# A change to a kernel

A Trainium2 kernel in raw Bass. Each change is traced through the code before it is run; then its result is given, and at the end why.

## The inputs

The reference program's inputs, by name, type and shape:

~~~text
L0_attn_x: float32 [16, 256, 128]
L0_attn_Wq: float32 [128, 128]
L0_attn_bq: float32 [128]
L0_attn_Wk: float32 [128, 32]
L0_attn_bk: float32 [32]
L0_attn_Wv: float32 [128, 32]
L0_attn_bv: float32 [32]
L0_attn_Wo: float32 [128, 128]
L0_attn_bo: float32 [128]
L0_attn_g1: float32 [128]
L0_attn_b1: float32 [128]
L0_attn_Wf1: float32 [128, 512]
L0_attn_bf1: float32 [512]
L0_attn_Wf2: float32 [512, 128]
L0_attn_bf2: float32 [128]
L0_attn_g2: float32 [128]
L0_attn_b2: float32 [128]
L0_ffn_gate_w: float32 [8, 128]
L0_ffn_w1: float32 [8, 448, 128]
L0_ffn_w2: float32 [8, 128, 448]
L0_ffn_w3: float32 [8, 448, 128]
~~~

## The kernel

This version passes the check below. Parts that the changes do not touch are left out, as marked.

~~~python
from contextlib import ExitStack
import numpy as np
import concourse.bass as bass
from concourse import mybir
P = 128
B, T, D = 16, 256, 128
NTOK = B * T
NT = NTOK // P
TPB = T // P
NH, NKV, HD = 16, 4, 8
G = NH // NKV
WIN = 32
NBLK = T // WIN
KW = 2 * WIN
UNITS = NBLK // 2
assert 2 * G * KW == 512 and UNITS == G
DFF = 512
FC = DFF // P
E, FE = 8, 448
EC = 4
ESTRIDE = EC * P
FULL = 3 * P
REST = FE - FULL
WIDE = 7 * P
assert FULL + 2 * REST + FULL == WIDE
LEAD = 7
TILES = 9
EARLY = LEAD + 1
MSTEPS = B - 1 - LEAD
SLOT_TILES = TILES * MSTEPS
assert SLOT_TILES >= (2 * NTOK + E * (P - 1)) // P
EPS = 1e-5
JITTER2 = 0.02
GROUPS_A = NT // 4
assert GROUPS_A == 1 + LEAD
QKV = (NH + 2 * NKV) * HD
VW = NKV * HD + NKV
XW = D + 2
NO_PAIR = 1e6
NEG = -1e30
def layer(nc, x, wqkv, bqkv, wo, bo, g1, b1, g2, b2, wf1, bf1, wf2, bf2, gate, w13, w2,
          ident, cosf, sinf, maskadd, qmask, vmask, tri, rev, tilegrid, slotgrid, xs, ys, out):
    F32, F32R, BF16, I32 = mybir.dt.float32, mybir.dt.float32r, mybir.dt.bfloat16, mybir.dt.int32
    ALU, ACT, AX = mybir.AluOpType, mybir.ActivationFunctionType, mybir.AxisListType
    ds = bass.ds
    ctx = ExitStack()
    with ctx:
        def sb(name, shape, dt=F32):
            return ctx.enter_context(nc.sbuf_tensor(name, shape, dt))[:]
        def sem(name):
            return ctx.enter_context(nc.semaphore(name))
# ... lines 52 to 64 left out
        cols_sb = sb("cols_sb", [P, 4 + FC])
        ident_sb = sb("ident_sb", [P, P])
        identb_sb = sb("identb_sb", [P, P], BF16)
        maskb_sb = sb("maskb_sb", [P, NBLK * KW], BF16)
        cos_sb = sb("cos_sb", [P, TPB * 160])
        sin_sb = sb("sin_sb", [P, TPB * 160])
        qmask_sb = sb("qmask_sb", [P, NKV])
        vmask_sb = sb("vmask_sb", [P, VW])
# ... lines 73 to 106 left out
        mult = sb("mult", [P, NT, 2])
# ... lines 108 to 118 left out
        kT = sb("kT", [P, 2, G, WIN + T])
        qbd = sb("qbd", [P, 2, NBLK, NKV, WIN])
        vt = sb("vt", [P, T])
        vbd = sb("vbd", [P, 2, NBLK + 1, VW])
        rmax = sb("rmax", [P, UNITS, 2, G])
        S = sb("S", [P, UNITS, 512])
        past = S.rearrange("p u c -> p (u c)")[:, 0:SLOT_TILES * 7]
        pT = sb("pT", [P, 2 * NBLK, G, WIN])
        rsum = sb("rsum", [P, NBLK, NKV])
        on = sb("on", [P, T])
        outT = sb("outT", [P, T])
# ... lines 130 to 145 left out
        bank = [ctx.enter_context(nc.psum_tensor(f"bank{i}", [P, 512], F32))[:] for i in range(8)]
        vp_bank, turn_bank = bank[2], bank[3]
# ... lines 148 to 150 left out
        mask_in, gate_in = sem("mask_in"), sem("gate_in")
        zeros_set, pool_consts, consts_set = sem("zeros_set"), sem("pool_consts"), sem("consts_set")
        xs_zeroed = sem("xs_zeroed")
        stats_a, aggr_a, rstd_a, var_a = sem("stats_a"), sem("aggr_a"), sem("rstd_a"), sem("var_a")
# ... lines 155 to 159 left out
        route_chain, route_exp, ranks_psum, pairs_ready = (sem("route_chain"), sem("route_exp"),
                                                           sem("ranks_psum"), sem("pairs_ready"))
# ... lines 162 to 164 left out
        rope_parts, rope_ready, heads_psum, kT_ready, qbd_ready = (sem("rope_parts"), sem("rope_ready"),
                                                                   sem("heads_psum"), sem("kT_ready"), sem("qbd_ready"))
        rope_parts_dve, rope_ready_dve = sem("rope_parts_dve"), sem("rope_ready_dve")
        vt_ready, vbd_ready, scores_psum, rowmax_ready, shifted = (sem("vt_ready"), sem("vbd_ready"),
                                                                   sem("scores_psum"), sem("rowmax_ready"), sem("shifted"))
        exp_ready, pT_ready, pv_psum, rsum_ready, pv_normed = (sem("exp_ready"), sem("pT_ready"), sem("pv_psum"),
                                                               sem("rsum_ready"), sem("pv_normed"))
        outT_ready, wo_psum, x1_ready, stats_2, aggr_2, var_2, rstd_2 = (
# ... lines 173 to 182 left out
        first_added, second_added, stored = sem("first_added"), sem("second_added"), sem("stored")
        g1c, b1c, g2c, b2c = (cols_sb[:, i:i + 1] for i in range(4))
        N_SMALL = 18
        spare_column = {s: i for i, s in enumerate(("aggr_a", "stats_a", "x1_ready", "stats_2",
                                                    "y_ready", "bo_added"))}
        def spare_of(name):
            return spare_sb[:, spare_column[name]:spare_column[name] + 1]
        def wait_apart_dve(name, semaphore, value):
            nc.vector.wait_ge(semaphore, value)
            nc.vector.memset(spare_of(name), 0.0)
        def wait_apart_pool(name, semaphore, value):
            nc.gpsimd.wait_ge(semaphore, value)
            return nc.gpsimd.tensor_tensor(spare_of(name), eps_sb[:, 0:1], eps_sb[:, 0:1], ALU.add)
        def bc(ap, shape):
            return ap.broadcast_to(shape)
        def exists(b):
            return not isinstance(b, int) or 0 <= b < B
        def is_last(k):
            return isinstance(k, int) and k == B - 1
        def after_last(k):
            return isinstance(k, int) and k == B
        def within(j):
            return not isinstance(j, int) or j < SLOT_TILES
        def some(n):
            return not isinstance(n, int) or n > 0
        def early(b):
            return isinstance(b, int) and b < EARLY
        def rope_count(b):
            return (rope_ready_dve, b + 1) if early(b) else (rope_ready, b + 1 - EARLY)
        def add_bias(ops, eng, b):
            eng.wait_ge(qkv_scaled, b + 1)
            if some(b):
                eng.wait_ge(heads_psum, b)
            rows = ds(b * TPB, TPB)
            ops.tensor_tensor(qkb, qkv_sb[:, rows, 0:160],
                              bc(bqkv_sb[:, 0:160].rearrange("p (a c) -> p a c", a=1), [P, TPB, 160]), ALU.add)
            ops.tensor_tensor(vb, bc(qkv_sb[:, rows, 160:QKV].rearrange("p t (a c) -> p t a c", a=1), [P, TPB, G, 32]),
                              bc(bqkv_sb[:, 160:QKV].rearrange("p (a b c) -> p a b c", a=1, b=1), [P, TPB, G, 32]),
                              ALU.add).then_inc(qkv_biased, 1)
# ... lines 222 to 294 left out
        def _(pool):
            nc.gpsimd.memset(blank_sb[:, :, 0:D], 0.0)
            nc.gpsimd.memset(blank_sb[:, :, D:D + 1], NO_PAIR)
            nc.gpsimd.memset(blank_sb[:, :, D + 1:XW], -1.0).then_inc(zeros_set, 1)
            nc.gpsimd.memset(inter[:, :, FULL:ESTRIDE], 0.0).then_inc(inter_cleared, 1)
            nc.gpsimd.memset(eps_sb, EPS)
            nc.gpsimd.memset(nhalf_sb, -0.5).then_inc(pool_consts, 1)
            pool.wait_ge(pool_consts, 1)
            def rstd_of_x(g):
# ... lines 304 to 327 left out
            def scatter(g, tiles):
                for t in (4 * g + i for i in tiles):
                    for c in range(2):
                        nc.gpsimd.indirect_dma_start(
                            xs, bass.IndirectOffsetOnAxis(ap=slot[:, t, c:c + 1], axis=0),
                            xn_sb[:, t, :], None).then_inc(scattered[g], 16)
            def scatter_y(m, i):
                if some(TILES * m + i):
                    pool.wait_ge(y_waited, TILES * m + i)
                pool.wait_ge(pair_ready, TILES * m + i + 1)
                wait_apart_pool("y_ready", y_ready, TILES * m + i + 1).then_inc(y_waited, 1)
                nc.gpsimd.indirect_dma_start(
                    ys, bass.IndirectOffsetOnAxis(ap=pair[:, i % 3:i % 3 + 1], axis=0), ysb[:, i % 3, :], None,
                    bounds_check=2 * NTOK - 1, oob_is_err=False).then_inc(y_stored[i % 3], 16)
# ... lines 342 to 344 left out
                    wait_apart_pool("bo_added", bo_added, b)
                nc.gpsimd.tensor_tensor(xn_sb[:, rows, 0:D], xn_sb[:, rows, 0:D],
                                        bc(bo_sb.rearrange("p (a d) -> p a d", a=1), [P, TPB, D]), ALU.add).then_inc(bo_added, 1)
            def step(k, m=None, group=None):
                def tiles(some_of):
                    for i in some_of if m is not None else ():
                        scatter_y(m, i)
                if some(0 if m is None else m):
                    tiles((-1,))
                if group is not None:
                    scatter(group, (0, 1))
                tiles((0,))
                if exists(k - 3):
                    rstd2_of(k - 3)
                if group is not None:
                    scatter(group, (2, 3))
                tiles((1,))
                if exists(k + 2) and not early(k + 2):
                    add_bias(nc.gpsimd, pool, k + 2)
                    rotate(nc.gpsimd, pool, k + 2)
                tiles((2, 3, 4, 5, 6, 7))
                if exists(k - 1):
                    if isinstance(k, int) and k <= LEAD:
                        pool.wait_ge(scattered[(k - 1) // 2], 8 * 16)
                    add_bo(k - 1)
            pool.wait_ge(slots_ready, 1)
            pool.wait_ge(xs_zeroed, 16 * ((SLOT_TILES + 7) // 8))
            scatter(0, range(4))
            pool.wait_ge(bias_ready, 1)
            for k in range(LEAD):
                step(k, group=k + 1)
            step(LEAD, 0)
            with pool.Fori(1, MSTEPS - 3) as m:
                step(m + LEAD, m)
            for m in range(MSTEPS - 3, MSTEPS):
                step(m + LEAD, m)
            scatter_y(MSTEPS, -1)
            def resid(i):
                group = slice(4 * i, 4 * i + 4)
                nc.gpsimd.tensor_tensor(x_sb[:, group, :], x_sb[:, group, :],
                                        bc(bf2_sb.rearrange("p (a d) -> p a d", a=1), [P, 4, D]), ALU.add).then_inc(resid_part, 1)
                pool.wait_ge(x1_ready, 2 * i + 2)
                pool.wait_ge(resid_part, i + 1)
                nc.gpsimd.tensor_tensor(x_sb[:, group, :], x_sb[:, group, :], xn_sb[:, group, 0:D], ALU.add).then_inc(resid_ready, 1)
            resid(0)
            resid(1)
            step(B - 1)
            resid(2)
            step(B)
            resid(3)
            step(B + 1)
            step(B + 2)
            for i in range(4, GROUPS_A):
                resid(i)
        @block.vector
        def _(dve):
# ... lines 401 to 484 left out
            nc.vector.tensor_scalar(dist, dist, 0.0, None, ALU.max).then_inc(dist_ready, 1)
            dve.wait_ge(gate_in, 64)
            nc.vector.tensor_copy(identb_sb, ident_sb)
            for p in range(2):
                last = nc.vector.tensor_copy(
                    vbd[:, p, 1:NBLK + 1, NKV * HD:VW],
                    bc(vmask_sb[:, NKV * HD:VW].rearrange("p (a c) -> p a c", a=1), [P, NBLK, NKV]))
# ... lines 492 to 514 left out
                    vbd[:, p, 1:NBLK + 1, 0:NKV * HD], vt.rearrange("p (n c) -> p n c", n=NBLK),
                    bc(vmask_sb[:, 0:NKV * HD].rearrange("p (a c) -> p a c", a=1), [P, NBLK, NKV * HD]),
                    ALU.mult).then_inc(vbd_ready, 1)
            def shift(b, u):
                dve.wait_ge(scores_psum, UNITS * b + u + 1)
                for n in range(2):
                    src = bank[u % 2][:, n * 256:(n + 1) * 256].rearrange("p (h g k) -> p g h k", h=2, k=WIN)
                    last = nc.vector.tensor_reduce(rmax[:, u, n, :], src, AX.XY, ALU.max)
                last.then_inc(rowmax_ready, 1)
                dve.wait_ge(rowmax_ready, UNITS * b + u + 1)
                if some(b):
                    dve.wait_ge(pT_ready, UNITS * b + u - (UNITS - 1))
                for n in range(2):
                    shape = [P, 2, G, WIN]
                    last = nc.vector.tensor_tensor(
                        S[:, u, n * 256:(n + 1) * 256].rearrange("p (h g k) -> p h g k", h=2, k=WIN),
                        bank[u % 2][:, n * 256:(n + 1) * 256].rearrange("p (h g k) -> p h g k", h=2, k=WIN),
                        bc(rmax[:, u, n, :].rearrange("p (a g b) -> p a g b", a=1, b=1), shape), ALU.subtract)
                last.then_inc(shifted, 1)
            def weights_T(b, u):
                dve.wait_ge(exp_ready, b + 1)
                if some(b):
                    dve.wait_ge(pv_psum, b)
                nc.vector.transpose(pT[:, 4 * u:4 * u + 4].rearrange("p n g q -> p (n g q)"), S[:, u, :]).then_inc(pT_ready, 1)
            def norm(b):
                dve.wait_ge(pv_psum, b + 1)
                pv = turn_bank[:, 0:NBLK * VW].rearrange("p (n c) -> p n c", c=VW)
                nc.vector.reciprocal(rsum, pv[:, :, NKV * HD:VW]).then_inc(rsum_ready, 1)
                dve.wait_ge(rsum_ready, b + 1)
                nc.vector.tensor_tensor(
                    on.rearrange("p (n h d) -> p n h d", h=NKV, d=HD),
                    pv[:, :, 0:NKV * HD].rearrange("p n (h d) -> p n h d", d=HD),
                    bc(rsum.rearrange("p n (h a) -> p n h a", a=1), [P, NBLK, NKV, HD]), ALU.mult).then_inc(pv_normed, 1)
                dve.wait_ge(pv_normed, b + 1)
                nc.vector.transpose(outT, on).then_inc(outT_ready, 1)
# ... lines 550 to 573 left out
            def take_xsT(m, i, p):
                j = TILES * m + i
                dve.wait_ge(xsT_psum, j + 1)
                if some(j - 1):
                    dve.wait_ge(h3_psum, j - 1)
                nc.vector.tensor_copy(xsT[:, p, :], y_bank[:, D:D + P]).then_inc(xsT_ready, 1)
# ... lines 580 to 593 left out
            def add_experts(i):
                dve.wait_ge(resid_ready, i + 1)
                if i == 0:
                    dve.wait_ge(ff_added, i + 1)
                dve.wait_ge(pairs_in[i % 4], 16 * (i // 4 + 1))
                for c in range(2):
                    for t in range(4 * i, 4 * i + 4):
                        last = nc.vector.scalar_tensor_tensor(
                            x_sb[:, t, :], yrow[:, i % 4, t % 4, c * D:(c + 1) * D], mult[:, t, c:c + 1],
                            x_sb[:, t, :], ALU.mult, ALU.add)
                    last.then_inc((first_added, second_added)[c], 1)
                    dve.wait_ge((first_added, second_added)[c], i + 1)
# ... lines 606 to 611 left out
            def step(k, p, m=None):
                def tile_split(i):
                    if m is not None and within(TILES * m + i):
                        take_xsT(m, i, (p + LEAD + i) % 2)
                def tile_gated(i):
                    if m is not None:
                        gated(m, i, (p + LEAD + i) % 2)
                tile_split(1)
                tile_gated(0)
                if exists(k - 1):
                    weights_T(k - 1, 0)
                if exists(k):
                    shift(k, 0)
                tile_split(2)
                tile_gated(1)
                if exists(k - 1):
                    weights_T(k - 1, 1)
                if exists(k):
                    values(k, p)
                if exists(k + 1):
                    values_T(k + 1)
                tile_split(3)
                tile_gated(2)
                if exists(k):
                    shift(k, 1)
                if exists(k - 1):
                    weights_T(k - 1, 2)
                tile_split(4)
                tile_gated(3)
                if exists(k - 3):
                    h2_of(k - 3)
                if exists(k):
                    shift(k, 2)
                if exists(k - 1):
                    weights_T(k - 1, 3)
                tile_split(5)
                tile_gated(4)
                if exists(k):
                    shift(k, 3)
                if after_last(k):
                    add_experts(0)
                    add_experts(1)
                tile_split(6)
                tile_gated(5)
                if exists(k + 2) and early(k + 2):
                    add_bias(nc.vector, dve, k + 2)
                    rotate(nc.vector, dve, k + 2)
                tile_split(7)
                tile_gated(6)
                tile_split(8)
                tile_gated(7)
                if exists(k - 2):
                    residual(k - 2)
                tile_split(9)
                tile_gated(8)
                if exists(k - 1):
                    norm(k - 1)
            dve.wait_ge(consts_set, 2)
            for k in range(LEAD):
                step(k, k % 2)
            take_xsT(0, 0, 0)
            step(LEAD, LEAD % 2, 0)
# ... lines 674 to 691 left out
        def _(act):
            act.dma_start(ident_sb, ident).then_inc(gate_in, 16)
            act.dma_start(wqkv_sb, wqkv).then_inc(gate_in, 16)
            act.dma_start(cols_sb[:, 0:1], g1).then_inc(gate_in, 16)
            act.dma_start(wg_sb[:, QKV:QKV + E], gate).then_inc(gate_in, 16)
            act.dma_start(maskb_sb, maskadd).then_inc(mask_in, 16)
            act.wait_ge(gate_in, 64)
            nc.scalar.activation(wg_sb[:, 0:QKV], wqkv_sb, ACT.Copy, scale=g1c).then_inc(wqkv_scaled, 1)
            def take_xnT(g):
                act.wait_ge(xnT_psum, g + 1)
                if some(g - 1):
                    act.wait_ge(qkv_psum, g - 1)
                nc.scalar.activation(xnT[:, g % 2, :], bank[g % 2], ACT.Copy).then_inc(xnT_ready, 1)
# ... lines 705 to 729 left out
            def take_keys(b, p):
                act.wait_ge(heads_psum, b + 1)
                if some(b - 1):
                    act.wait_ge(scores_psum, G * (b - 1))
                for g in range(G):
                    rows = slice(g * 32, (g + 1) * 32)
                    last = nc.scalar.activation(kT[rows, p, g, WIN:WIN + T], turn_bank[rows, T:2 * T], ACT.Copy)
                last.then_inc(kT_ready, 1)
            def take_queries(b, p):
                for h in range(NKV):
                    last = nc.scalar.activation(qbd[:, p, :, h, :], turn_bank[:, 0:T].rearrange("p (n q) -> p n q", q=WIN),
                                                ACT.Copy, scale=qmask_sb[:, h:h + 1])
                last.then_inc(qbd_ready, 1)
            def exps(b):
                act.wait_ge(shifted, UNITS * b + UNITS)
                nc.scalar.activation(S, S, ACT.Exp).then_inc(exp_ready, 1)
            def silu(m, i, p):
                j = TILES * m + i
                act.wait_ge(h1_psum, j + 1)
                if some(j - 1):
                    act.wait_ge(inter_ready, j - 1)
                nc.scalar.activation(act1[REST:P, p, FULL:ESTRIDE], h1_bank[0:REST, FULL:ESTRIDE], ACT.Silu)
                nc.scalar.activation(act1[:, p, 0:FULL], h1_bank[:, 0:FULL], ACT.Silu).then_inc(silu_ready, 1)
            def take_y(m, i):
                act.wait_ge(y_psum, TILES * m + i + 1)
                if some(TILES // 3 * m + i // 3):
                    act.wait_ge(y_stored[i % 3], 16 * (TILES // 3 * m + i // 3))
                nc.scalar.activation(ysb[:, i % 3, :], y_bank[:, 0:D], ACT.Copy).then_inc(y_ready, 1)
# ... lines 758 to 764 left out
            def step(k, p, m=None):
                def gates(i):
                    if is_last(k) and i in (0, 1, 3, 5):
                        gelu((0, 1, 3, 5).index(i))
                    if m is not None:
                        silu(m, i, (p + LEAD + i) % 2)
                def products(i):
                    if m is not None and some(TILES * m + i + 1):
                        take_y(m, i)
                gates(0)
                products(-1)
                gates(1)
                products(0)
                if exists(k + 1):
                    take_keys(k + 1, 1 - p)
                gates(2)
                products(1)
                if exists(k + 1):
                    take_queries(k + 1, 1 - p)
                gates(3)
                products(2)
                gates(4)
                products(3)
                if exists(k - 3):
                    take_h2T(k - 3)
                gates(5)
                products(4)
                gates(6)
                if exists(k):
                    exps(k)
                products(5)
                gates(7)
                products(6)
                gates(8)
                products(7)
# ... lines 800 to 816 left out
        def _(pe):
# ... lines 818 to 856 left out
                    nc.tensor.transpose(turn_bank[:, T + t * P:T + (t + 1) * P], kr[:, t].rearrange("p g c -> p (g c)"), ident_sb)
                    last = nc.tensor.transpose(vp_bank[:, cols], vb[:, t].rearrange("p g c -> p (g c)"), ident_sb)
                last.then_inc(heads_psum, 1)
            def scores(b, p, u):
                if u == 0:
                    pe.wait_ge(qbd_ready, b + 1)
                    pe.wait_ge(kT_ready, b + 1)
                if some(UNITS * b + u - 1):
                    pe.wait_ge(shifted, UNITS * b + u - 1)
                nc.tensor.matmul(bank[u % 2], identb_sb,
                                 bc(maskb_sb[:, 4 * u * WIN:(4 * u + 4) * WIN].rearrange("p (h a k) -> p h a k", a=1, k=WIN),
                                    [P, 4, G, WIN]), start=True, stop=False)
                for i in range(2):
                    n = 2 * u + i
                    last = nc.tensor.matmul(
                        bank[u % 2][:, i * 256:(i + 1) * 256], qbd[:, p, n].rearrange("p h q -> p (h q)"),
                        kT[:, p, :, n * WIN:n * WIN + KW].rearrange("p g (h k) -> p h g k", k=WIN), start=False, stop=(i == 1))
                last.then_inc(scores_psum, 1)
            def transpose_h2(b):
                pe.wait_ge(h2_ready, b + 1)
                if some(b):
                    pe.wait_ge(h2T_ready, b)
                for t in range(TPB):
                    last = nc.tensor.transpose(turn_bank[:, t * P:(t + 1) * P], h2[:, t, :], ident_sb)
                last.then_inc(h2T_psum, 1)
            def attend(b, p, quarter, h2T_out):
                if quarter == 0:
                    pe.wait_ge(pT_ready, UNITS * b + UNITS)
                    pe.wait_ge(vbd_ready, b + 1)
                    if some(h2T_out):
                        pe.wait_ge(h2T_ready, h2T_out)
                for n in range(quarter * NBLK // 4, (quarter + 1) * NBLK // 4):
                    for i in range(2):
                        last = nc.tensor.matmul(turn_bank[:, n * VW:(n + 1) * VW],
                                                pT[:, 2 * n + i].rearrange("p g q -> p (g q)"),
                                                vbd[:, p, n + i, :], start=(i == 0), stop=(i == 1))
                if quarter == 3:
                    last.then_inc(pv_psum, 1)
            def project(b, vt_out):
# ... lines 896 to 964 left out
            def step(k, p, m=None):
                def tile_up(i):
                    if is_last(k):
                        last_step_part(i)
                    if m is not None and i > 0 and within(TILES * m + i):
                        up_products(m, i, (p + LEAD + i) % 2)
                        if within(TILES * m + i + 1):
                            transpose_xs(m, i + 1)
                    if m is not None:
                        if i == 0 and some(m):
                            expert[-1] = expert_of(TILES * m - 1)
                        if 0 < i < TILES:
                            expert[i] = expert_of(TILES * m + i)
                def tile_down(i):
                    if m is not None and i == 0:
                        expert[0] = expert_of(TILES * m)
                    if m is not None and some(TILES * m + i + 1):
                        down_product(m, i, (p + LEAD + i) % 2, TILES * m + i + 3 if within(TILES * m + i + 2) else SLOT_TILES,
                                     expert[i])
                expert = {}
                tile_up(0)
                if exists(k):
                    scores(k, p, 0)
                tile_down(-1)
                tile_up(1)
                if exists(k + 1):
                    heads(k + 1)
                tile_down(0)
                tile_up(2)
                if exists(k):
                    scores(k, p, 1)
                tile_down(1)
                tile_up(3)
                if exists(k):
                    scores(k, p, 2)
                tile_down(2)
                tile_up(4)
                if exists(k):
                    scores(k, p, 3)
                if exists(k + 1):
                    pe.wait_ge(kT_ready, k + 2)
                    pe.wait_ge(qbd_ready, k + 2)
# ... lines 1007 to 1032 left out
                tile_down(7)
                if m is not None:
                    tile_up(TILES)
            pe.wait_ge(mask_in, 16)
            heads(0)
            pe.wait_ge(kT_ready, 1)
            pe.wait_ge(qbd_ready, 1)
# ... lines 1040 to 1063 left out
def constants():
    f32 = np.float32
    p = np.arange(P)
    half = HD // 2
# ... lines 1068 to 1070 left out
    c, s = np.cos(freqs).astype(f32), np.sin(freqs).astype(f32)
    cosf = np.tile(np.concatenate([c, c], 1), (1, 20)).reshape(TPB, P, 160).transpose(1, 0, 2).reshape(P, -1)
    sinf = np.tile(np.concatenate([-s, s], 1), (1, 20)).reshape(TPB, P, 160).transpose(1, 0, 2).reshape(P, -1)
    q, k = (p % WIN)[:, None], np.arange(KW)[None, :]
    valid = (k - WIN <= q) & (k > q)
    allowed = np.repeat(valid[:, None, :], NBLK, 1)
    allowed[:, 0, :WIN] = False
    maskadd = np.where(allowed, 0.0, NEG).reshape(P, -1).astype(f32)
    qmask = np.where((p // HD % NKV)[:, None] == np.arange(NKV), 1.0 / np.sqrt(f32(HD)), 0.0).astype(f32)
    col = np.concatenate([np.repeat(np.arange(NKV), HD), np.arange(NKV)])
    vmask = ((p // WIN)[:, None] == col).astype(f32)
    tri = (p[:, None] < p[None, :]).astype(f32)
    rev = np.broadcast_to(E - np.arange(E), (P, E)).astype(f32)
    grid = np.broadcast_to(P * np.arange(SLOT_TILES)[:, None], (P, SLOT_TILES, 7)).reshape(P, -1).astype(f32)
    slotgrid = (np.arange(SLOT_TILES)[None, :] * P + p[:, None]).astype(f32)
    return {"slotgrid": slotgrid, "ident": np.eye(P, dtype=f32), "cosf": cosf, "sinf": sinf, "maskadd": maskadd, "qmask": qmask,
            "vmask": vmask, "tri": tri, "rev": rev, "tilegrid": grid}
def laid_out(i):
    def rows(v):
        return np.broadcast_to(v, (P, v.shape[0]))
    heads = (NKV, G, HD)
    wq = i["L0_attn_Wq"].reshape(D, *heads).transpose(0, 2, 1, 3).reshape(D, D)
    bq = i["L0_attn_bq"].reshape(heads).transpose(1, 0, 2).reshape(D)
    w1, w3 = i["L0_ffn_w1"], i["L0_ffn_w3"]
    w13 = np.concatenate([w1, w3[:, FULL:], w3[:, :FULL]], 1).transpose(0, 2, 1).reshape(E * D, WIDE)
    w2 = np.zeros((E, EC, P, D), i["L0_ffn_w2"].dtype)
    w2[:, :FULL // P] = i["L0_ffn_w2"][:, :, :FULL].transpose(0, 2, 1).reshape(E, FULL // P, P, D)
    w2[:, FULL // P, P - REST:] = i["L0_ffn_w2"][:, :, FULL:].transpose(0, 2, 1)
    w2 = w2.transpose(2, 0, 1, 3).reshape(P, E * ESTRIDE)
    return {
        "x": i["L0_attn_x"].reshape(NTOK, D),
        "wqkv": np.concatenate([wq, i["L0_attn_Wk"], i["L0_attn_Wv"]], 1),
        "bqkv": rows(np.concatenate([bq, i["L0_attn_bk"], i["L0_attn_bv"]])),
        "wo": i["L0_attn_Wo"].reshape(*heads, D).transpose(1, 0, 2, 3).reshape(D, D),
        "bo": rows(i["L0_attn_bo"]),
        "g1": i["L0_attn_g1"].reshape(D, 1), "b1": i["L0_attn_b1"].reshape(D, 1),
        "g2": i["L0_attn_g2"].reshape(D, 1), "b2": i["L0_attn_b2"].reshape(D, 1),
        "wf1": i["L0_attn_Wf1"], "bf1": i["L0_attn_bf1"].reshape(FC, P).T,
        "wf2": i["L0_attn_Wf2"].reshape(FC, P, D).transpose(1, 0, 2).reshape(P, -1),
        "bf2": rows(i["L0_attn_bf2"]),
        "gate": i["L0_ffn_gate_w"].T,
        "w13": w13, "w2": w2,
    }
def kernel(**inputs):
    import concourse.bacc as bacc
    import ml_dtypes
    from concourse.bass_utils import run_bass_kernel_spmd
    arrays = laid_out({k: np.asarray(v) for k, v in inputs.items()})
    arrays.update(constants())
    arrays["maskadd"] = arrays["maskadd"].astype(ml_dtypes.bfloat16)
    nc = bacc.Bacc("TRN2", target_bir_lowering=False, num_devices=1)
    feeds, aps = {}, {}
    for name, a in arrays.items():
        a = np.ascontiguousarray(a)
        feeds[f"in_{name}"] = a
        aps[name] = nc.dram_tensor(f"in_{name}", a.shape, mybir.dt.from_np(a.dtype), kind="ExternalInput").ap()
    for name, shape in (("xs", (SLOT_TILES * P, XW)), ("ys", (2 * NTOK, D))):
        aps[name] = nc.dram_tensor(f"scratch_{name}", shape, mybir.dt.float32, kind="Internal").ap()
    aps["out"] = nc.dram_tensor("out_dram", (NTOK, D), mybir.dt.float32, kind="ExternalOutput").ap()
# ... lines 1130 to 1133 left out
~~~

## The check

Each version is built for the chip and then run in the instruction-level simulator with its race detector on. The run must end, and the outputs must be finite and agree with the reference within bounds. A version can fail by a data race, a semaphore race, a deadlock, NaN or inf, wrong values, a read of memory that it has not written, or a refusal by the build. The simulator fills memory that was never written with NaN and refuses most reads of bytes that still belong to an earlier tile. The race detector takes semaphore waits and drains, with what follows from them, as order. Queue order serves between TensorE's matmuls and transposes, except in the row-tile case below; on another engine it does not order a compute instruction's write after an earlier compute instruction's read, whatever the distance. It also counts as data races, when nothing orders them, two engines on one PSUM bank and 32-partition quadrant, reads included; two matmuls from different row tiles of one tiling mode into one bank and quadrant; and two Pool instructions in which different Q7 cores both read or both write the same 16 partitions, the cores being counted from each operand's start partition. A wait on an engine's compute instruction covers its earlier compute instructions. Most reads of SBUF or PSUM bytes last written under another tensor's name are refused, padding included.

## Change 1, to the kernel above

~~~diff
--- before.py
+++ after.py
@@ -11,9 +11,9 @@
 G = NH // NKV
 WIN = 32
 NBLK = T // WIN
-KW = 2 * WIN
-UNITS = NBLK // 2
-assert 2 * G * KW == 512 and UNITS == G
+HALF = NBLK // 2
+GW = G * WIN
+assert HALF * GW == 512
 DFF = 512
 FC = DFF // P
 E, FE = 8, 448
@@ -39,7 +39,7 @@
 NO_PAIR = 1e6
 NEG = -1e30
 def layer(nc, x, wqkv, bqkv, wo, bo, g1, b1, g2, b2, wf1, bf1, wf2, bf2, gate, w13, w2,
-          ident, cosf, sinf, maskadd, qmask, vmask, tri, rev, tilegrid, slotgrid, xs, ys, out):
+          ident, cosf, sinf, older, newer, qmask, vmask, tri, rev, tilegrid, slotgrid, xs, ys, out):
     F32, F32R, BF16, I32 = mybir.dt.float32, mybir.dt.float32r, mybir.dt.bfloat16, mybir.dt.int32
     ALU, ACT, AX = mybir.AluOpType, mybir.ActivationFunctionType, mybir.AxisListType
     ds = bass.ds
@@ -65,7 +65,9 @@
         cols_sb = sb("cols_sb", [P, 4 + FC])
         ident_sb = sb("ident_sb", [P, P])
         identb_sb = sb("identb_sb", [P, P], BF16)
-        maskb_sb = sb("maskb_sb", [P, NBLK * KW], BF16)
+        neg_sb = sb("neg_sb", [P, GW], BF16)
+        older_sb = sb("older_sb", [P, WIN], I32)
+        newer_sb = sb("newer_sb", [P, WIN])
         cos_sb = sb("cos_sb", [P, TPB * 160])
         sin_sb = sb("sin_sb", [P, TPB * 160])
         qmask_sb = sb("qmask_sb", [P, NKV])
@@ -120,10 +122,12 @@
         qbd = sb("qbd", [P, 2, NBLK, NKV, WIN])
         vt = sb("vt", [P, T])
         vbd = sb("vbd", [P, 2, NBLK + 1, VW])
-        rmax = sb("rmax", [P, UNITS, 2, G])
-        S = sb("S", [P, UNITS, 512])
-        past = S.rearrange("p u c -> p (u c)")[:, 0:SLOT_TILES * 7]
-        pT = sb("pT", [P, 2 * NBLK, G, WIN])
+        dv = sb("dv", [P, 2, NBLK, VW])
+        rmax = sb("rmax", [P, 2, HALF * G])
+        S = sb("S", [P, 2, 512])
+        pT = sb("pT", [P, NBLK, G, WIN])
+        pO = sb("pO", [P, NBLK, G, WIN])
+        past = pO.rearrange("p n g q -> p (n g q)")[:, 0:SLOT_TILES * 7]
         rsum = sb("rsum", [P, NBLK, NKV])
         on = sb("on", [P, T])
         outT = sb("outT", [P, T])
@@ -165,8 +169,10 @@
         rope_parts, rope_ready, heads_psum, kT_ready, qbd_ready = (sem("rope_parts"), sem("rope_ready"),
                                                                    sem("heads_psum"), sem("kT_ready"), sem("qbd_ready"))
         rope_parts_dve, rope_ready_dve = sem("rope_parts_dve"), sem("rope_ready_dve")
-        vt_ready, vbd_ready, scores_psum, rowmax_ready, shifted = (sem("vt_ready"), sem("vbd_ready"),
-                                                                   sem("scores_psum"), sem("rowmax_ready"), sem("shifted"))
+        vt_ready, vbd_ready, own_psum, older_psum, own_kept = (sem("vt_ready"), sem("vbd_ready"),
+                                                               sem("own_psum"), sem("older_psum"), sem("own_kept"))
+        chosen, rowmax_ready, shifted, pO_ready, pO_ready_dve, dv_ready = (
+            sem("chosen"), sem("rowmax_ready"), sem("shifted"), sem("pO_ready"), sem("pO_ready_dve"), sem("dv_ready"))
         exp_ready, pT_ready, pv_psum, rsum_ready, pv_normed = (sem("exp_ready"), sem("pT_ready"), sem("pv_psum"),
                                                                sem("rsum_ready"), sem("pv_normed"))
         outT_ready, wo_psum, x1_ready, stats_2, aggr_2, var_2, rstd_2 = (
@@ -183,7 +189,7 @@
         first_added, second_added, stored = sem("first_added"), sem("second_added"), sem("stored")
         g1c, b1c, g2c, b2c = (cols_sb[:, i:i + 1] for i in range(4))
         N_SMALL = 18
-        spare_column = {s: i for i, s in enumerate(("aggr_a", "stats_a", "x1_ready", "stats_2",
+        spare_column = {s: i for i, s in enumerate(("aggr_a", "stats_a", "older_psum", "x1_ready", "stats_2",
                                                     "y_ready", "bo_added"))}
         def spare_of(name):
             return spare_sb[:, spare_column[name]:spare_column[name] + 1]
@@ -209,6 +215,17 @@
             return isinstance(b, int) and b < EARLY
         def rope_count(b):
             return (rope_ready_dve, b + 1) if early(b) else (rope_ready, b + 1 - EARLY)
+        def in_lead(b):
+            return isinstance(b, int) and b < LEAD - 1
+        def part_count(b):
+            return (pO_ready_dve, b + 1) if in_lead(b) else (pO_ready, b + 2 - LEAD)
+        def newer_part(ops, eng, b):
+            ready = pO_ready_dve if in_lead(b) else pO_ready
+            eng.wait_ge(pT_ready, 2 * b + 2)
+            if some(b):
+                eng.wait_ge(pv_psum, b)
+            ops.tensor_tensor(pO.rearrange("p n g q -> p (n g) q"), pT.rearrange("p n g q -> p (n g) q"),
+                              bc(newer_sb.rearrange("p (a q) -> p a q", a=1), [P, NBLK * G, WIN]), ALU.mult).then_inc(ready, 1)
         def add_bias(ops, eng, b):
             eng.wait_ge(qkv_scaled, b + 1)
             if some(b):
@@ -297,6 +314,8 @@
             nc.gpsimd.memset(blank_sb[:, :, D:D + 1], NO_PAIR)
             nc.gpsimd.memset(blank_sb[:, :, D + 1:XW], -1.0).then_inc(zeros_set, 1)
             nc.gpsimd.memset(inter[:, :, FULL:ESTRIDE], 0.0).then_inc(inter_cleared, 1)
+            nc.gpsimd.memset(neg_sb, NEG)
+            nc.gpsimd.memset(dv[:, :, 1:NBLK, NKV * HD:VW], 0.0)
             nc.gpsimd.memset(eps_sb, EPS)
             nc.gpsimd.memset(nhalf_sb, -0.5).then_inc(pool_consts, 1)
             pool.wait_ge(pool_consts, 1)
@@ -345,12 +364,20 @@
                     wait_apart_pool("bo_added", bo_added, b)
                 nc.gpsimd.tensor_tensor(xn_sb[:, rows, 0:D], xn_sb[:, rows, 0:D],
                                         bc(bo_sb.rearrange("p (a d) -> p a d", a=1), [P, TPB, D]), ALU.add).then_inc(bo_added, 1)
-            def step(k, m=None, group=None):
+            def value_steps(b, p):
+                pool.wait_ge(vbd_ready, b + 1)
+                if some(b - 1):
+                    pool.wait_ge(pv_psum, b - 1)
+                nc.gpsimd.tensor_tensor(dv[:, p, :, 0:NKV * HD], vbd[:, p, 1:NBLK + 1, 0:NKV * HD],
+                                        vbd[:, p, 0:NBLK, 0:NKV * HD], ALU.subtract).then_inc(dv_ready, 1)
+            def step(k, p, m=None, group=None):
                 def tiles(some_of):
                     for i in some_of if m is not None else ():
                         scatter_y(m, i)
                 if some(0 if m is None else m):
                     tiles((-1,))
+                if exists(k - 1) and not in_lead(k - 1):
+                    newer_part(nc.gpsimd, pool, k - 1)
                 if group is not None:
                     scatter(group, (0, 1))
                 tiles((0,))
@@ -359,10 +386,13 @@
                 if group is not None:
                     scatter(group, (2, 3))
                 tiles((1,))
+                if exists(k):
+                    value_steps(k, p)
+                tiles((2,))
                 if exists(k + 2) and not early(k + 2):
                     add_bias(nc.gpsimd, pool, k + 2)
                     rotate(nc.gpsimd, pool, k + 2)
-                tiles((2, 3, 4, 5, 6, 7))
+                tiles((3, 4, 5, 6, 7))
                 if exists(k - 1):
                     if isinstance(k, int) and k <= LEAD:
                         pool.wait_ge(scattered[(k - 1) // 2], 8 * 16)
@@ -371,13 +401,15 @@
             pool.wait_ge(xs_zeroed, 16 * ((SLOT_TILES + 7) // 8))
             scatter(0, range(4))
             pool.wait_ge(bias_ready, 1)
+            pool.wait_ge(mask_in, 32)
             for k in range(LEAD):
-                step(k, group=k + 1)
-            step(LEAD, 0)
-            with pool.Fori(1, MSTEPS - 3) as m:
-                step(m + LEAD, m)
+                step(k, k % 2, group=k + 1)
+            step(LEAD, LEAD % 2, 0)
+            with pool.Fori(0, (MSTEPS - 4) // 2) as i:
+                step(2 * i + LEAD + 1, (LEAD + 1) % 2, 2 * i + 1)
+                step(2 * i + LEAD + 2, LEAD % 2, 2 * i + 2)
             for m in range(MSTEPS - 3, MSTEPS):
-                step(m + LEAD, m)
+                step(m + LEAD, (m + LEAD) % 2, m)
             scatter_y(MSTEPS, -1)
             def resid(i):
                 group = slice(4 * i, 4 * i + 4)
@@ -388,12 +420,12 @@
                 nc.gpsimd.tensor_tensor(x_sb[:, group, :], x_sb[:, group, :], xn_sb[:, group, 0:D], ALU.add).then_inc(resid_ready, 1)
             resid(0)
             resid(1)
-            step(B - 1)
+            step(B - 1, (B - 1) % 2)
             resid(2)
-            step(B)
+            step(B, B % 2)
             resid(3)
-            step(B + 1)
-            step(B + 2)
+            step(B + 1, (B + 1) % 2)
+            step(B + 2, B % 2)
             for i in range(4, GROUPS_A):
                 resid(i)
         @block.vector
@@ -485,6 +517,8 @@
             nc.vector.tensor_scalar(dist, dist, 0.0, None, ALU.max).then_inc(dist_ready, 1)
             dve.wait_ge(gate_in, 64)
             nc.vector.tensor_copy(identb_sb, ident_sb)
+            nc.vector.tensor_copy(dv[:, :, 0, NKV * HD:VW],
+                                  bc(vmask_sb[:, NKV * HD:VW].rearrange("p (a c) -> p a c", a=1), [P, 2, NKV]))
             for p in range(2):
                 last = nc.vector.tensor_copy(
                     vbd[:, p, 1:NBLK + 1, NKV * HD:VW],
@@ -515,27 +549,25 @@
                     vbd[:, p, 1:NBLK + 1, 0:NKV * HD], vt.rearrange("p (n c) -> p n c", n=NBLK),
                     bc(vmask_sb[:, 0:NKV * HD].rearrange("p (a c) -> p a c", a=1), [P, NBLK, NKV * HD]),
                     ALU.mult).then_inc(vbd_ready, 1)
-            def shift(b, u):
-                dve.wait_ge(scores_psum, UNITS * b + u + 1)
-                for n in range(2):
-                    src = bank[u % 2][:, n * 256:(n + 1) * 256].rearrange("p (h g k) -> p g h k", h=2, k=WIN)
-                    last = nc.vector.tensor_reduce(rmax[:, u, n, :], src, AX.XY, ALU.max)
-                last.then_inc(rowmax_ready, 1)
-                dve.wait_ge(rowmax_ready, UNITS * b + u + 1)
-                if some(b):
-                    dve.wait_ge(pT_ready, UNITS * b + u - (UNITS - 1))
-                for n in range(2):
-                    shape = [P, 2, G, WIN]
-                    last = nc.vector.tensor_tensor(
-                        S[:, u, n * 256:(n + 1) * 256].rearrange("p (h g k) -> p h g k", h=2, k=WIN),
-                        bank[u % 2][:, n * 256:(n + 1) * 256].rearrange("p (h g k) -> p h g k", h=2, k=WIN),
-                        bc(rmax[:, u, n, :].rearrange("p (a g b) -> p a g b", a=1, b=1), shape), ALU.subtract)
-                last.then_inc(shifted, 1)
-            def weights_T(b, u):
+            def shift(b, h):
+                row = "p (a k) -> p a k"
+                half = S[:, h].rearrange(row, k=WIN)
+                dve.wait_ge(own_kept, 2 * b + h + 1)
+                wait_apart_dve("older_psum", older_psum, 2 * b + h + 1)
+                nc.vector.copy_predicated(half, bc(older_sb.rearrange("p (a k) -> p a k", a=1), [P, HALF * G, WIN]),
+                                          bank[1].rearrange(row, k=WIN)).then_inc(chosen, 1)
+                dve.wait_ge(chosen, 2 * b + h + 1)
+                nc.vector.tensor_reduce(rmax[:, h], half, AX.X, ALU.max).then_inc(rowmax_ready, 1)
+                dve.wait_ge(rowmax_ready, 2 * b + h + 1)
+                nc.vector.tensor_tensor(half, half, bc(rmax[:, h].rearrange("p (a k) -> p a k", k=1), [P, HALF * G, WIN]),
+                                        ALU.subtract).then_inc(shifted, 1)
+            def weights_T(b, h):
                 dve.wait_ge(exp_ready, b + 1)
                 if some(b):
                     dve.wait_ge(pv_psum, b)
-                nc.vector.transpose(pT[:, 4 * u:4 * u + 4].rearrange("p n g q -> p (n g q)"), S[:, u, :]).then_inc(pT_ready, 1)
+                    semaphore, value = part_count(b - 1)
+                    dve.wait_ge(semaphore, value)
+                nc.vector.transpose(pT[:, HALF * h:HALF * h + HALF].rearrange("p n g q -> p (n g q)"), S[:, h]).then_inc(pT_ready, 1)
             def norm(b):
                 dve.wait_ge(pv_psum, b + 1)
                 pv = turn_bank[:, 0:NBLK * VW].rearrange("p (n c) -> p n c", c=VW)
@@ -620,12 +652,11 @@
                 tile_gated(0)
                 if exists(k - 1):
                     weights_T(k - 1, 0)
-                if exists(k):
-                    shift(k, 0)
+                    weights_T(k - 1, 1)
+                    if in_lead(k - 1):
+                        newer_part(nc.vector, dve, k - 1)
                 tile_split(2)
                 tile_gated(1)
-                if exists(k - 1):
-                    weights_T(k - 1, 1)
                 if exists(k):
                     values(k, p)
                 if exists(k + 1):
@@ -633,21 +664,15 @@
                 tile_split(3)
                 tile_gated(2)
                 if exists(k):
-                    shift(k, 1)
-                if exists(k - 1):
-                    weights_T(k - 1, 2)
+                    shift(k, 0)
                 tile_split(4)
                 tile_gated(3)
                 if exists(k - 3):
                     h2_of(k - 3)
-                if exists(k):
-                    shift(k, 2)
-                if exists(k - 1):
-                    weights_T(k - 1, 3)
                 tile_split(5)
                 tile_gated(4)
                 if exists(k):
-                    shift(k, 3)
+                    shift(k, 1)
                 if after_last(k):
                     add_experts(0)
                     add_experts(1)
@@ -667,6 +692,7 @@
                 if exists(k - 1):
                     norm(k - 1)
             dve.wait_ge(consts_set, 2)
+            dve.wait_ge(mask_in, 32)
             for k in range(LEAD):
                 step(k, k % 2)
             take_xsT(0, 0, 0)
@@ -694,7 +720,8 @@
             act.dma_start(wqkv_sb, wqkv).then_inc(gate_in, 16)
             act.dma_start(cols_sb[:, 0:1], g1).then_inc(gate_in, 16)
             act.dma_start(wg_sb[:, QKV:QKV + E], gate).then_inc(gate_in, 16)
-            act.dma_start(maskb_sb, maskadd).then_inc(mask_in, 16)
+            act.dma_start(older_sb, older).then_inc(mask_in, 16)
+            act.dma_start(newer_sb, newer).then_inc(mask_in, 16)
             act.wait_ge(gate_in, 64)
             nc.scalar.activation(wg_sb[:, 0:QKV], wqkv_sb, ACT.Copy, scale=g1c).then_inc(wqkv_scaled, 1)
             def take_xnT(g):
@@ -730,7 +757,7 @@
             def take_keys(b, p):
                 act.wait_ge(heads_psum, b + 1)
                 if some(b - 1):
-                    act.wait_ge(scores_psum, G * (b - 1))
+                    act.wait_ge(older_psum, 2 * (b - 1))
                 for g in range(G):
                     rows = slice(g * 32, (g + 1) * 32)
                     last = nc.scalar.activation(kT[rows, p, g, WIN:WIN + T], turn_bank[rows, T:2 * T], ACT.Copy)
@@ -740,8 +767,13 @@
                     last = nc.scalar.activation(qbd[:, p, :, h, :], turn_bank[:, 0:T].rearrange("p (n q) -> p n q", q=WIN),
                                                 ACT.Copy, scale=qmask_sb[:, h:h + 1])
                 last.then_inc(qbd_ready, 1)
+            def keep_own(b, h):
+                act.wait_ge(own_psum, 2 * b + h + 1)
+                if some(b):
+                    act.wait_ge(pT_ready, 2 * b)
+                nc.scalar.activation(S[:, h], bank[0], ACT.Copy).then_inc(own_kept, 1)
             def exps(b):
-                act.wait_ge(shifted, UNITS * b + UNITS)
+                act.wait_ge(shifted, 2 * b + 2)
                 nc.scalar.activation(S, S, ACT.Exp).then_inc(exp_ready, 1)
             def silu(m, i, p):
                 j = TILES * m + i
@@ -773,6 +805,8 @@
                         take_y(m, i)
                 gates(0)
                 products(-1)
+                if exists(k):
+                    keep_own(k, 0)
                 gates(1)
                 products(0)
                 if exists(k + 1):
@@ -783,6 +817,8 @@
                     take_queries(k + 1, 1 - p)
                 gates(3)
                 products(2)
+                if exists(k):
+                    keep_own(k, 1)
                 gates(4)
                 products(3)
                 if exists(k - 3):
@@ -857,21 +893,28 @@
                     nc.tensor.transpose(turn_bank[:, T + t * P:T + (t + 1) * P], kr[:, t].rearrange("p g c -> p (g c)"), ident_sb)
                     last = nc.tensor.transpose(vp_bank[:, cols], vb[:, t].rearrange("p g c -> p (g c)"), ident_sb)
                 last.then_inc(heads_psum, 1)
-            def scores(b, p, u):
-                if u == 0:
+            def own_scores(b, p, h):
+                if h == 0:
                     pe.wait_ge(qbd_ready, b + 1)
                     pe.wait_ge(kT_ready, b + 1)
-                if some(UNITS * b + u - 1):
-                    pe.wait_ge(shifted, UNITS * b + u - 1)
-                nc.tensor.matmul(bank[u % 2], identb_sb,
-                                 bc(maskb_sb[:, 4 * u * WIN:(4 * u + 4) * WIN].rearrange("p (h a k) -> p h a k", a=1, k=WIN),
-                                    [P, 4, G, WIN]), start=True, stop=False)
-                for i in range(2):
-                    n = 2 * u + i
-                    last = nc.tensor.matmul(
-                        bank[u % 2][:, i * 256:(i + 1) * 256], qbd[:, p, n].rearrange("p h q -> p (h q)"),
-                        kT[:, p, :, n * WIN:n * WIN + KW].rearrange("p g (h k) -> p h g k", k=WIN), start=False, stop=(i == 1))
-                last.then_inc(scores_psum, 1)
+                if some(2 * b + h):
+                    pe.wait_ge(own_kept, 2 * b + h)
+                for i in range(HALF):
+                    n = HALF * h + i
+                    last = nc.tensor.matmul(bank[0][:, i * GW:(i + 1) * GW], qbd[:, p, n].rearrange("p h q -> p (h q)"),
+                                            kT[:, p, :, (n + 1) * WIN:(n + 2) * WIN], start=True, stop=True)
+                last.then_inc(own_psum, 1)
+            def older_scores(b, p, h):
+                if some(2 * b + h):
+                    pe.wait_ge(chosen, 2 * b + h)
+                for i in range(HALF):
+                    n = HALF * h + i
+                    if n == 0:
+                        last = nc.tensor.matmul(bank[1][:, 0:GW], identb_sb, neg_sb, start=True, stop=True)
+                    else:
+                        last = nc.tensor.matmul(bank[1][:, i * GW:(i + 1) * GW], qbd[:, p, n].rearrange("p h q -> p (h q)"),
+                                                kT[:, p, :, n * WIN:(n + 1) * WIN], start=True, stop=True)
+                last.then_inc(older_psum, 1)
             def transpose_h2(b):
                 pe.wait_ge(h2_ready, b + 1)
                 if some(b):
@@ -881,15 +924,16 @@
                 last.then_inc(h2T_psum, 1)
             def attend(b, p, quarter, h2T_out):
                 if quarter == 0:
-                    pe.wait_ge(pT_ready, UNITS * b + UNITS)
-                    pe.wait_ge(vbd_ready, b + 1)
+                    semaphore, value = part_count(b)
+                    pe.wait_ge(semaphore, value)
+                    pe.wait_ge(dv_ready, b + 1)
                     if some(h2T_out):
                         pe.wait_ge(h2T_ready, h2T_out)
                 for n in range(quarter * NBLK // 4, (quarter + 1) * NBLK // 4):
-                    for i in range(2):
-                        last = nc.tensor.matmul(turn_bank[:, n * VW:(n + 1) * VW],
-                                                pT[:, 2 * n + i].rearrange("p g q -> p (g q)"),
-                                                vbd[:, p, n + i, :], start=(i == 0), stop=(i == 1))
+                    to = turn_bank[:, n * VW:(n + 1) * VW]
+                    if n > 0:
+                        nc.tensor.matmul(to, pT[:, n].rearrange("p g q -> p (g q)"), vbd[:, p, n, :], start=True, stop=False)
+                    last = nc.tensor.matmul(to, pO[:, n].rearrange("p g q -> p (g q)"), dv[:, p, n, :], start=(n == 0), stop=True)
                 if quarter == 3:
                     last.then_inc(pv_psum, 1)
             def project(b, vt_out):
@@ -984,7 +1028,7 @@
                 expert = {}
                 tile_up(0)
                 if exists(k):
-                    scores(k, p, 0)
+                    own_scores(k, p, 0)
                 tile_down(-1)
                 tile_up(1)
                 if exists(k + 1):
@@ -992,15 +1036,15 @@
                 tile_down(0)
                 tile_up(2)
                 if exists(k):
-                    scores(k, p, 1)
+                    older_scores(k, p, 0)
                 tile_down(1)
                 tile_up(3)
                 if exists(k):
-                    scores(k, p, 2)
+                    own_scores(k, p, 1)
                 tile_down(2)
                 tile_up(4)
                 if exists(k):
-                    scores(k, p, 3)
+                    older_scores(k, p, 1)
                 if exists(k + 1):
                     pe.wait_ge(kT_ready, k + 2)
                     pe.wait_ge(qbd_ready, k + 2)
@@ -1033,7 +1077,7 @@
                 tile_down(7)
                 if m is not None:
                     tile_up(TILES)
-            pe.wait_ge(mask_in, 16)
+            pe.wait_ge(pool_consts, 1)
             heads(0)
             pe.wait_ge(kT_ready, 1)
             pe.wait_ge(qbd_ready, 1)
@@ -1071,11 +1115,8 @@
     c, s = np.cos(freqs).astype(f32), np.sin(freqs).astype(f32)
     cosf = np.tile(np.concatenate([c, c], 1), (1, 20)).reshape(TPB, P, 160).transpose(1, 0, 2).reshape(P, -1)
     sinf = np.tile(np.concatenate([-s, s], 1), (1, 20)).reshape(TPB, P, 160).transpose(1, 0, 2).reshape(P, -1)
-    q, k = (p % WIN)[:, None], np.arange(KW)[None, :]
-    valid = (k - WIN <= q) & (k > q)
-    allowed = np.repeat(valid[:, None, :], NBLK, 1)
-    allowed[:, 0, :WIN] = False
-    maskadd = np.where(allowed, 0.0, NEG).reshape(P, -1).astype(f32)
+    older = (np.arange(WIN)[None, :] > (p % WIN)[:, None]).astype(np.int32)
+    newer = (np.arange(WIN)[None, :] >= (p % WIN)[:, None]).astype(f32)
     qmask = np.where((p // HD % NKV)[:, None] == np.arange(NKV), 1.0 / np.sqrt(f32(HD)), 0.0).astype(f32)
     col = np.concatenate([np.repeat(np.arange(NKV), HD), np.arange(NKV)])
     vmask = ((p // WIN)[:, None] == col).astype(f32)
@@ -1083,7 +1124,7 @@
     rev = np.broadcast_to(E - np.arange(E), (P, E)).astype(f32)
     grid = np.broadcast_to(P * np.arange(SLOT_TILES)[:, None], (P, SLOT_TILES, 7)).reshape(P, -1).astype(f32)
     slotgrid = (np.arange(SLOT_TILES)[None, :] * P + p[:, None]).astype(f32)
-    return {"slotgrid": slotgrid, "ident": np.eye(P, dtype=f32), "cosf": cosf, "sinf": sinf, "maskadd": maskadd, "qmask": qmask,
+    return {"slotgrid": slotgrid, "ident": np.eye(P, dtype=f32), "cosf": cosf, "sinf": sinf, "older": older, "newer": newer, "qmask": qmask,
             "vmask": vmask, "tri": tri, "rev": rev, "tilegrid": grid}
 def laid_out(i):
     def rows(v):
@@ -1113,11 +1154,9 @@
     }
 def kernel(**inputs):
     import concourse.bacc as bacc
-    import ml_dtypes
     from concourse.bass_utils import run_bass_kernel_spmd
     arrays = laid_out({k: np.asarray(v) for k, v in inputs.items()})
     arrays.update(constants())
-    arrays["maskadd"] = arrays["maskadd"].astype(ml_dtypes.bfloat16)
     nc = bacc.Bacc("TRN2", target_bir_lowering=False, num_devices=1)
     feeds, aps = {}, {}
     for name, a in arrays.items():
~~~

### Trace

1. Hunks in order.
- Constants: KW and UNITS go; HALF = 4, GW = 128.
- Arguments: `older`, `newer` replace `maskadd`.
- SBUF: `maskb_sb` goes; `neg_sb`, `older_sb` (I32), `newer_sb`, `dv` and `pO` come; `S` becomes [P,2,512], `pT` [P,8,4,32], `rmax` [P,2,16]; `past` moves from `S` to `pO`.
- Semaphores: `scores_psum` goes; `own_psum`, `older_psum`, `own_kept`, `chosen`, `pO_ready`, `pO_ready_dve`, `dv_ready` come. A seventh spare column.
- Helpers: `in_lead`, `part_count`, `newer_part`.
- Pool: two memsets, `value_steps`, `newer_part`, parity `p`, a loop by two, `mask_in` 32.
- Vector: `dv` ones, new `shift`, `weights_T`, step order, `mask_in` 32.
- Scalar: two mask DMAs, `take_keys` count, `keep_own`, `exps` count.
- PE: `own_scores` in bank 0, `older_scores` in bank 1, `attend`, first wait on `pool_consts`.
- Host: the masks.

2. Is the folded window the same arithmetic? The old mask allowed an older key when k > q, and an own key at k' = k-32 when k' <= q. Each column k in 0..31 therefore has exactly one allowed source. `older` is k > p%WIN, with score partitions ordered (h q), so `copy_predicated` puts the older score exactly there. After the 32x32 transpose, partitions carry k and `newer` is q >= k. `attend` gives sum(w·v_old) + sum(newer·w·(v_own - v_old)), the wanted sum. Denominator: `vbd` ones cover n > 0 with `dv` ones 0; for n = 0 only `dv` is used, with ones copied from vmask. Block 0's older scores are about -1e30 and exponentiate to 0. The values hold.

3. Shapes. `S[:, h]` is (n g k) = 4·4·32 = 512; `pT[:, 4h:4h+4]` is (n g q) = 512. Own keys of block n are at (n+1)·32 in `kT`, last 256..288 = WIN+T. `older_sb` broadcasts to [P,16,32], `newer_sb` to [P,32,32]. `past` needs 72·7 = 504 of 1024 columns. All consistent.

4. Are the operands legal? `copy_predicated` has one PSUM input, `bank[1]`, with an SBUF integer mask and SBUF output, all from partition 0; the Trainium skill's PSUM page allows VectorE one PSUM tensor input. Pool's new instructions touch only SBUF. The bf16 identity and bf16 `neg_sb` agree. Four `start=True` matmuls in one bank use disjoint columns and each is complete, so clearing bits leaves the earlier data intact.

5. Bank 0: can PE overwrite scores before they are copied? `own_scores` waits `own_kept` 2b+h: (0,1) waits 1, (8,0) waits 16, (15,1) waits 31, each the preceding copy. Bank 1: `older_scores` waits `chosen` at the same counts, set by the only reader. The first trips have no wait, and neither had the old scores u=0 and u=1 at the same positions on those banks. Whether a left-out last-step part uses these banks cannot be seen.

6. `S`. `keep_own(b,h)` waits `pT_ready` 2b, so both transposes of b-1 have finished; those waited for `exps(b-1)`. `shift` waits `own_kept`, then `older_psum`; the reduce waits `chosen`, the subtract waits `rowmax_ready`. Is `rmax` rewritten before an earlier subtract read it? The `chosen` wait is on a later Vector instruction, so it covers that subtract.

7. `pT` and `pO`. `weights_T(b)` waits `pv_psum` b and part b-1. At k=7, b-1 = 5 is in the lead: `pO_ready_dve` 6, six increments for batches 0..5. At k=8, b-1 = 6 gives `pO_ready` 1, Pool's first. At b=15, part 14 gives 9 = batches 6..14. `newer_part(b)` waits `pT_ready` 2b+2 and `pv_psum` b, so `attend(b-1)` is over. `attend` reads `pT` behind the part's semaphore, which follows both transposes.

8. `dv` and `vbd`. `value_steps(b)` waits `vbd_ready` b+1, and `pv_psum` b-1, meaning `attend(b-2)` on the same parity is done. `attend` waits `dv_ready` b+1, which also covers Pool's zero memset; Vector's `dv` ones precede any part on Vector. `vbd` now has a reader on Pool: can `values(b)` overwrite it? Its wait is left out; if that is on `pv_psum`, `attend(b-2)` had waited for `dv_ready`, so the Pool read is covered. Block 0 of `vbd` was already read whole by the old `attend`; its writer is not printed, and it is not in the printed Pool preamble.

9. Masks and constants. `mask_in` receives 16 + 16, and every wait is now 32, so no partial count is used. `neg_sb` is set before the memset that raises `pool_consts`, and PE waits on that. `take_keys(b)` waits `older_psum` 2(b-1), the last of batch b-2; its PE matmuls come after the own ones, so both reads of `kT` and `qbd` are covered.

10. `past` in `pO`: the first overwrite is `newer_part(0)` on Vector after `pT_ready` 2, a later Vector increment, which covers any table reading on that engine. `table` is left out, so its other readers are not checked.

11. Deadlock, middle step k=9. PE `own(9,0)` needs `own_kept` 18 from step 8. Scalar `keep_own(9,0)` needs `pT_ready` 18, which Vector gives after split 1 and gated 0; those need only silu 0, issued before `keep_own`. Vector's transposes need `exp_ready` 9, `pv_psum` 8 and part 7, all from step 8. PE `older(9,0)` follows `tile_up(2)`, which needs split 2, ahead of `shift(9,0)` on Vector. `own(9,1)` needs `keep_own(9,0)`; `older(9,1)` needs `chosen` 19 from that `shift`. `keep_own(9,1)` stands after `products(2)`, whose down product needs gated 2, ahead of `shift(9,0)`. `shift(9,1)` precedes split 6, and `exps` stands after gates 6. No circle.

12. Pool in that step: after y tile -1, `newer_part(8)` needs `pT_ready` 18. `value_steps(9)` follows tiles 0 and 1 and needs `values(9)`, which Vector reaches before split 3. `take_y(5)` needs tile 2's scatter, after `value_steps`; nothing before `values(9)` needs it. `attend(8)` needs `newer_part(8)` and `dv_ready` 9 from step 8. Clear.

13. Ends. The Pool loop (0, 2) gives m = 1,2 then 3,4, then 5..7, as before; k = 8 has p 0, k = 9 p 1. At k = 15 Pool serves the last y tile and resid 0 and 1 before `newer_part(14)`; the old Pool already had `rstd2_of(12)` behind the same entries, and the resid waits are for x1 counts 2 and 4. Step 16 handles part 15.

14. Space: 4096 + 1024 + 4096 bytes leave; 4096 + 2304 + 256 + 256 arrive. It shrinks by 2304 bytes. Six more semaphores net. `spare_sb` now needs seven columns; its width is left out.

15. Weighing: no printed line breaks an order, a count or a value. Riskiest is Pool's read of `vbd` and its write of `dv`, closed by `pe.wait_ge(dv_ready, b + 1)` ahead of `pv_psum`. The unseen spare width and the unseen waits in `values` remain as doubts. The forecast is a pass.

Verdict before the run: it passes the check (chance of passing: 77 in 100).

### Result

The version passed the check. It also gave the right result on a Trainium2 chip.

## Why change 1 passed

A near version failed with a data race:

~~~text
RaceCondition: Single-core race (core 0)
WRITE(S) without proper synchronization with prior op READ(S) which is DVE instruction #181, but this WRITE is only synchronized with DVE instructions through #171.
Prior Instruction I-1559 : DVE TensorReduce wait:S[route_chain]>=33 out=[dt.float32@tef_set:[[72, 128], [1, 72]]] in=[dt.float32@S_set:[[1024, 128], [7, 72], [1, 7]]] op=AluOpType.add axis=AxisListType.X  update:S[route_chain]++1
Current Instruction I-3424 : ACT Activation wait:S[own_psum]>=1 out=[dt.float32@S_set:[[1024, 128], [1, 512]]] in=[dt.float32@bank0_set:[[512, 128], [1, 512]], 0, 1, 0] func=ActivationFunctionType.Copy  update:S[own_kept]++1
~~~

From that version to this one:

~~~diff
--- before.py
+++ after.py
@@ -126,7 +126,7 @@
         rmax = sb("rmax", [P, 2, HALF * G])
         S = sb("S", [P, 2, 512])
-        past = S.rearrange("p h c -> p (h c)")[:, 0:SLOT_TILES * 7]
         pT = sb("pT", [P, NBLK, G, WIN])
         pO = sb("pO", [P, NBLK, G, WIN])
+        past = pO.rearrange("p n g q -> p (n g q)")[:, 0:SLOT_TILES * 7]
         rsum = sb("rsum", [P, NBLK, NKV])
         on = sb("on", [P, T])
@@ -317,5 +317,4 @@
             nc.gpsimd.memset(neg_sb, NEG)
             nc.gpsimd.memset(dv[:, :, 1:NBLK, NKV * HD:VW], 0.0)
-            nc.gpsimd.memset(dv[:, :, 0, NKV * HD:VW], 1.0)
             nc.gpsimd.memset(eps_sb, EPS)
             nc.gpsimd.memset(nhalf_sb, -0.5).then_inc(pool_consts, 1)
@@ -519,4 +518,6 @@
             dve.wait_ge(gate_in, 64)
             nc.vector.tensor_copy(identb_sb, ident_sb)
+            nc.vector.tensor_copy(dv[:, :, 0, NKV * HD:VW],
+                                  bc(vmask_sb[:, NKV * HD:VW].rearrange("p (a c) -> p a c", a=1), [P, 2, NKV]))
             for p in range(2):
                 last = nc.vector.tensor_copy(
~~~

The place most easily broken is the scratch view `past`. The old kernel laid it over `S`, whose first attention write was `shift` on Vector, behind `dve.wait_ge(rowmax_ready, UNITS * b + u + 1)`. That wait is on a later Vector increment, so it covered the routing reads.

Change 1 gives that first write to Scalar: `keep_own(0, 0)` waits only for `own_psum` 1, since `if some(b)` skips the `pT_ready` wait at b = 0. The near version kept `past` in `S`. Its message names the pair: Vector's `TensorReduce` #181 reads 72·7 columns of `S`, while Scalar's `Activation` writes 512, synchronized with Vector only through #171.

The passing version has `past = pO.rearrange("p n g q -> p (n g q)")[:, 0:SLOT_TILES * 7]`. The first attention write of `pO` is `newer_part(0)`, on Vector, behind `eng.wait_ge(pT_ready, 2 * b + 2)`. That count comes from Vector transposes issued after routing, so it covers the reduce. The other lines of that diff do not bear on this race: the ones of `dv` block 0 change from a Pool memset of 1.0 in every column to a copy of the masked ones in `vmask`, without which block 0's denominators would add the weights of all four partition groups.

The deciding rule is the check's: a wait on an engine's compute instruction covers its earlier compute instructions. Queue order alone would not order this write after the earlier read.

The trace in hindsight. Step 10 decided it: it found `newer_part(0)` as the first overwrite and the `pT_ready` 2 wait that covers Vector's reads. Step 15 ranked Pool's `vbd` and `dv` accesses as riskier.

Step 5, "set by the only reader": `take_xnT` also reads `bank[g % 2]`, so bank 1 for odd g; `copy_predicated` is the printed reader of the older scores.

Step 11, "those need only silu 0": at k = 9, m = 2, split 1 has j = 19 and waits `xsT_psum` 20 and `h3_psum` 18 as well.

Steps 5, 8, 10 and 14 left doubts on unseen lines: a last-step part, the wait in `values`, readers in `table`, the spare width. The pass settles them for the check; the chip also gave the right result.

To carry over. When a change gives a buffer's first write to another engine, list every earlier view that shares its bytes, and find the wait that holds on the first trip, where `if some(b)` guards skip theirs.
